# A change to a kernel

A Trainium2 kernel in raw Bass. Each change is traced through the code before it is run; then its result is given, and at the end why.

## The kernel

This version passes the check below. Lines that stand in the diff are not repeated here, as marked.

~~~python
from contextlib import ExitStack
import concourse.bass as bass
from concourse import mybir
F32 = mybir.dt.float32
F32R = mybir.dt.float32r
F16 = mybir.dt.float16
I32 = mybir.dt.int32
U32 = mybir.dt.uint32
ALU = mybir.AluOpType
# ... lines 10 to 15 stand in the diff
def plan(table_rows):
    nt = len(table_rows)
    least = min(table_rows)
    small = [f for f in range(nt) if table_rows[f] == least]
    onehot = sorted(small[-(ONEHOT - 1):] + small[:1])
    runs = []
    for n in range(nt + 1):
        if n - 1 in onehot:
            continue
        if runs and runs[-1][-1] == n - 1 and len(runs[-1]) < MAX_ROUND:
            runs[-1].append(n)
        else:
            runs.append([n])
    return onehot, runs
def pair_weight_pieces(nv, half, per_chunk):
    def triu(n, m):
        return n * nv - n * (n + 1) // 2 + m - n - 1
    pieces = []
    for m in range(nv - 1):
        pieces.append((triu(m, m + 1), min(half, nv - 1 - m), m // per_chunk, m % per_chunk * half, 1))
    for n in range(half):
        m = nv - half + n
        while m < nv:
            cnt = min(nv - m, per_chunk - m % per_chunk)
            pieces.append((triu(n, m), cnt, m // per_chunk, m % per_chunk * half + n + nv - m - 1, half - 1))
            m += cnt
    return pieces
def dlrm_tower(nc, r_dense, ids, tables, W1, b1, W2, b2, W3, out):
    B, NT = ids.shape
    D = r_dense.shape[1]
    F1, F2 = W1.shape[1], W2.shape[1]
    NV = NT + 1
    HALF = (NV - 1) // 2
    PAIRS = NV * HALF
    TILES = B // P
    UNITS = TILES // 2
    Q = 2 * P
    NJ, NI = 4, P // 4
    HI = NI // 2
    F1C, F2C = F1 // P, F2 // P
    PC = -(-PAIRS // P)
    MC = NV // PC
    KP = MC * HALF
    WIDE = NV + HALF
    onehot, rounds = plan([t.shape[0] for t in tables])
    NR = len(rounds)
    flat = [n for r in rounds for n in r]
    place = {n: i for i, n in enumerate(flat)}
    V = tables[onehot[0]].shape[0]
    CH = 8
    VP = V // CH
    assert VP * CH == V and VP <= P and V <= 2048 and D == P and UNITS % 2 == 0 and NR % 2 == 1
    assert NV % 2 == 1 and MC * PC == NV and KP <= P and HI * NV <= 512
    w1_pieces = pair_weight_pieces(NV, HALF, MC)
    SHUFFLED = 16 * NJ * PC
# ... lines 71 to 76 stand in the diff
            return ctx.enter_context(nc.sbuf_tensor(name, shape, dt))
        def psum(name, shape, dt):
            return ctx.enter_context(nc.psum_tensor(name, shape, dt))
        def sem(name):
            return ctx.enter_context(nc.semaphore(name))
        T = sb("T", [P, 2, Q, NV], F32)
        tab_hi = sb("tab_hi", [P, ONEHOT, CH, D], F32R)
        tab_lo = sb("tab_lo", [P, ONEHOT, CH, D], F32R)
        hot = sb("hot", [P, 2, CH, Q], F32R)
        rows = sb("rows", [P, 2, len(flat), D], F32)
        gram = sb("gram", [P, NV, Q // NJ], F32)
        pairs = sb("pairs", [P, 2, PC, Q], F32)
        w1 = sb("w1", [P, PC + 1, F1], F32)
        w2 = sb("w2", [P, F1C, F2], F32)
        w3 = sb("w3", [P, F2C], F32)
        bias1 = sb("bias1", [P, F1C], F32)
        bias2 = sb("bias2", [P, F2C], F32)
        h1 = sb("h1", [P, F1C, Q], F32)
        h2 = sb("h2", [P, F2C, 2, P], F32)
# ... lines 96 to 119 stand in the diff
        shuffled = [sem(f"shuffled{i}") for i in range(2)]
        dots_last_stored = [sem(f"dots_last_stored{l}") for l in range(2)]
        shuffled_last = [sem(f"shuffled_last{l}") for l in range(2)]
        stored = sem("stored")
# ... lines 124 to 140 stand in the diff
        look_free = sem("look_free")
        gram_done = sem("gram_done")
        gram_free = sem("gram_free")
        l1_done = sem("l1_done")
        h1_ready = sem("h1_ready")
        l2_done = sem("l2_done")
        h2_ready = sem("h2_ready")
        l3_done = sem("l3_done")
        y_ready = sem("y_ready")
        ids_v = ids.rearrange("(p t) f -> p t f", p=P)
        dense_v = r_dense.rearrange("(p t) d -> p t d", p=P)
        T_tile = [[T[:, par].rearrange("p (j l i) n -> p l n j i", j=NJ, l=2)[:, l] for l in range(2)]
                  for par in range(2)]
        QJ = Q // NJ
        def tile_of(it, a, l):
            return 4 * it + 2 * a + l
        def ids_bank(u):
            banks = [mlp_ps[:, 0].rearrange("p f q -> p (f q)"), mlp_ps[:, 1].rearrange("p f q -> p (f q)"),
                     look_ps[:, 0], look_ps[:, 1]]
            return banks[u // 2][:, u % 2 * Q:(u % 2 + 1) * Q]
        turns = [[("turn", l, r) for r in range(NR)] for l in range(2)]
        looks = [("look", k) for k in range(ONEHOT)]
        EARLY = ONEHOT // 2
        START = looks[:EARLY] + turns[0] + looks[EARLY:]
        SECOND = [turns[1][0], looks[NR], turns[1][1], turns[1][2], *looks[NR + 1:ONEHOT - 1], *turns[1][3:],
                  looks[ONEHOT - 1]]
# ... lines 167 to 186 stand in the diff
        @block.sync
        def _(sp):
            def load_idx(it, a, l):
                t, s = tile_of(it, a, l), (2 * a + l) % 4
                sp.dma_start(idx[:, s, :], ids_v[:, bass.ds(t, 1), :].rearrange("p a f -> p (a f)")
                             ).then_inc(idx_landed[s], 16)
            def load_dense(it, a, l):
                t = tile_of(it, a, l)
                sp.dma_start(rows[:, l, place[0], :], dense_v[:, bass.ds(t, 1), :].rearrange("p a d -> p (a d)")
                             ).then_inc(dense_landed[l], 16)
            def load_raw(k):
                if k >= RAWS:
                    sp.wait_ge(lo_ready, k - RAWS + 1)
                sp.dma_start(raw[k % RAWS], tables[onehot[k]].rearrange("(p c) d -> p (c d)", c=CH)
                             ).then_inc(raw_landed[k % RAWS], 16)
            def load_weights():
                for w_row, cnt, c, r, step in w1_pieces:
                    sp.dma_start(w1[r:r + step * (cnt - 1) + 1:step, c, :], W1[w_row:w_row + cnt, :]
                                 ).then_inc(weights_landed, 16)
                sp.dma_start(w1[:, PC, :], W1[PAIRS:PAIRS + D, :]).then_inc(weights_landed, 16)
                sp.dma_start(w2[:], W2.rearrange("(c p) f -> p c f", p=P)).then_inc(weights_landed, 16)
                with nc.allow_non_contiguous_dma(reason="a few hundred words"):
# ... lines 209 to 215 stand in the diff
                    if not last:
                        sp.wait_ge(turned, 2 * NR + NR * (tile_of(it, a, l) + 1))
                        load_dense(it, a + 1, l)
                        if l == 0:
                            load_idx(it, a + 1, 1)
                    if l == 0 and weights:
                        load_weights()
                if last:
                    for l in range(2):
                        shuffle_last(l)
                    return
                sp.wait_ge(gram_free, 2 + 4 * (2 * it + a + 1))
                rows_v = dots[a % 2].rearrange("j (m n i) -> (j m) n i", m=NI, n=WIDE)
                sp.dma_start(rows_v[:, 0:NV, :], gram[:]).then_inc(dots_stored, 16)
                sp.dma_start(rows_v[:, NV:WIDE, :], gram[:, 0:HALF]).then_inc(dots_stored, 16)
                sp.wait_ge(dots_stored, 32 * (2 * it + a + 1))
                for c in range(PC):
                    first, step = MC * c * WIDE + MC * c + 1, WIDE + 1
                    for j in range(NJ):
                        src = dots[a % 2, j, first * QJ:(first + MC * step) * QJ].rearrange("(m x) -> m x", m=MC)
                        sp.dma_start(pairs[0:KP, a % 2, c, j * QJ:(j + 1) * QJ],
                                     src[:, 0:HALF * QJ].rearrange("m (k i) -> m k i", i=QJ)
                                     ).then_inc(shuffled[a % 2], 16)
            def shuffle_last(l):
                sp.wait_ge(gram_free, 2 + 2 * (TILES - 1 + l))
                dst = dots_last[l, 0:NV].rearrange("m n (j i) -> j m n i", j=NJ)
                for j in range(NJ):
                    sp.dma_start(dst[j], gram_last[l][32 * j:32 * j + NV]).then_inc(dots_last_stored[l], 16)
                sp.wait_ge(dots_last_stored[l], 16 * NJ)
                flat_dots = dots_last[l].rearrange("m n s -> (m n s)")
                for c in range(PC):
                    first, step = MC * c * WIDE + MC * c + 1, WIDE + 1
                    src = flat_dots[first * P:(first + MC * step) * P].rearrange("(m x) -> m x", m=MC)
                    sp.dma_start(pairs[0:KP, 1, c, l * P:(l + 1) * P],
                                 src[:, 0:HALF * P].rearrange("m (k s) -> m k s", s=P)
# ... lines 251 to 268 stand in the diff
        @block.gpsimd
        def _(pool):
            nc.gpsimd.memset(ident[:], 0.0).then_inc(ident_zero, 1)
            pool.wait_ge(ident_zero, 1)
            nc.gpsimd.affine_select(out=ident[:], in_=ident[:], compare_op=ALU.not_equal, fill=1.0, base=0,
# ... lines 274 to 282 stand in the diff
                pool.wait_ge(turned, NR * (t + 1))
                pool.sem_inc(tiles_begun, 1)
                for r in range(NR):
                    for n in rounds[r]:
                        if n == 0:
                            continue
                        pool.indirect_dma_start(
                            rows[:, l, place[n], :], None, tables[n - 1],
                            bass.IndirectOffsetOnAxis(ap=idx[:, s, n - 1:n].bitcast(U32), axis=0),
                        ).then_inc(rows_landed[l][r], 16)
            with pool.Fori(0, UNITS // 2) as it:
                for a in range(2):
                    for l in range(2):
# ... lines 296 to 310 stand in the diff
                    dve.wait_ge(hi_ready, k - 1)
                nc.vector.tensor_scalar(top[k % 2].bitcast(I32), raw[k % RAWS].bitcast(I32), -(1 << LOW_BITS), None,
                                        ALU.bitwise_and).then_inc(top_ready, 1)
# ... lines 314 to 326 stand in the diff
                for h in range(2):
                    dve.wait_ge(gram_done, 2 * tile_of(it, a, l) + h + 1)
                    i0 = l * NI + h * HI
                    nc.vector.tensor_copy(
                        gram[:, :, i0:i0 + HI],
                        gram_ps[:, h, 0:HI * NV].rearrange("p (i n) -> p n i", n=NV)).then_inc(gram_free, 1)
            def gram_last_out(l):
                for h in range(2):
                    dve.wait_ge(gram_done, 2 * (TILES - 2 + l) + h + 1)
                    dots_v = gram_ps[:, h, 0:HI * NV].rearrange("p (i n) -> p n i", n=NV)
# ... lines 337 to 389 stand in the diff
                act.wait_ge(l1_done, 2 * (2 * it + a) + half + 1)
                for f in range(half * F1C // 2, (half + 1) * F1C // 2):
                    nc.scalar.activation(h1[:, f], mlp_ps[:, half, f % 2], ACT.Relu, bias=bias1[:, f:f + 1]
                                         ).then_inc(h1_ready, 1)
            def h2_out(it, a):
                act.wait_ge(l2_done, 2 * it + a + 1)
                for f in range(F2C):
                    nc.scalar.activation(h2[:, f].rearrange("p l (j i) -> p j l i", j=NJ),
                                         mlp_ps[:, 0, f].rearrange("p (j l i) -> p j l i", j=NJ, l=2),
                                         ACT.Relu, bias=bias2[:, f:f + 1]
                                         ).then_inc(h2_ready, 1)
            def y_out(it, a):
                act.wait_ge(l3_done, 2 * it + a + 1)
                nc.scalar.copy(y[:, bass.ds(tile_of(it, a, 0), 2)], mlp_ps[:, 1, 0, 0:2]).then_inc(y_ready, 1)
            def unit(it, a, order, layer1=True, layer2=True):
                for r in range(NR):
                    if order is ORDER:
                        turn_out(it, a, 0, r, r + 1, order)
                        if layer2 and r == NR - 2:
# ... lines 409 to 426 stand in the diff
                    hot_out(0, 0, k - 1, START)
                if k == EARLY:
                    turn_out(0, 0, 0, 0, NR, START)
            hot_out(0, 0, ONEHOT - 1, START)
            unit(0, 0, FIRST, layer1=False, layer2=False)
            unit(0, 1, ORDER, layer2=False)
            with act.Fori(1, UNITS // 2 - 1) as it:
                unit(it, 0, ORDER)
                unit(it, 1, ORDER)
            end = UNITS // 2 - 1
            unit(end, 0, ORDER)
            turn_out(end, 1, 0, 0, NR - 1, LAST)
            h2_out(end, -1)
# ... lines 440 to 452 stand in the diff
                    for f in range(half * F1C // 2, (half + 1) * F1C // 2):
                        nc.scalar.activation(h1[:, f, l * P:(l + 1) * P], last_l1(l, f), ACT.Relu,
                                             bias=bias1[:, f:f + 1]).then_inc(h1_ready, 1)
                act.wait_ge(l2_done, UNITS + l)
                for f in range(F2C):
                    nc.scalar.activation(h2[:, f, l], last_l2(l, f), ACT.Relu, bias=bias2[:, f:f + 1]
                                         ).then_inc(h2_ready, 1)
                act.wait_ge(l3_done, UNITS + l)
                nc.scalar.copy(y[:, TILES - 2 + l:TILES - 1 + l], last_l3(l)).then_inc(y_ready, 1)
# ... lines 462 to 486 stand in the diff
                use = 2 * it + a + 1
                for r in range(first_round, end_round):
                    if 0 in rounds[r]:
# ... lines 490 to 502 stand in the diff
                        for j in range(NJ):
                            q = (j * 2 + l) * NI + h * HI + i
                            mm = pe.matmul(gram_ps[32 * j:32 * j + NV, h, i * NV:(i + 1) * NV],
                                           T[:, a % 2, q, :], T[:, a % 2, q, 0:NV], start=True, stop=True)
                    mm.then_inc(gram_done, 1)
            def layer1(it, a, first, end):
                for i in range(first, end):
                    f, c = i // (PC + 1), i % (PC + 1)
                    if i == 0:
                        pe.wait_ge(weights_landed, WEIGHTS)
                        pe.wait_ge(shuffled[a % 2], SHUFFLED * (it + a // 2 + 1))
                    kk = P if c == PC else KP
                    rhs = T[:, a % 2, :, 0] if c == PC else pairs[:kk, a % 2, c]
                    mm = pe.matmul(mlp_ps[:, f * 2 // F1C, f % 2], w1[:kk, c, f * P:(f + 1) * P], rhs,
                                   start=(c == 0), stop=(c == PC))
                    if c == PC and f % 2 == 1:
                        mm.then_inc(l1_done, 1)
            def layer2(it, a, first, end):
                for i in range(first, end):
                    f, c = i // F1C, i % F1C
                    if i == 0:
                        pe.wait_ge(h1_ready, F1C * (2 * it + a + 1))
                    mm = pe.matmul(mlp_ps[:, 0, f], w2[:, c, f * P:(f + 1) * P], h1[:, c],
                                   start=(c == 0), stop=(c == F1C - 1))
                    if i == F2C * F1C - 1:
                        mm.then_inc(l2_done, 1)
            def layer3(it, a):
                pe.wait_ge(h2_ready, F2C * (2 * it + a + 1))
                for l in range(2):
                    for c in range(F2C):
                        mm = pe.matmul(mlp_ps[:, 1, 0, l:l + 1], h2[:, c, l], w3[:, c:c + 1],
                                       start=(c == 0), stop=(c == F2C - 1))
                mm.then_inc(l3_done, 1)
            def unit(it, a, order, mlp1=True, mlp2=True):
                def look(k):
                    lookup(it, a + 1, k, order, (it, a))
                for r in range(NR):
                    if order is ORDER:
                        turn(it, a, 0, r, r + 1, order)
                        if mlp2 and r < NR - 1:
                            layer2(it, a - 2, L2_CUT[r], L2_CUT[r + 1])
                        if mlp2 and r == NR - 1:
                            layer3(it, a - 2)
                        look(r)
                if order is ORDER:
                    products(it, a, 0, turns[0][-1], order)
                else:
                    products(it, a, 0, START[-1], START)
                    for r in range(NR):
                        look(r)
                for r in range(NR):
                    turn(it, a, 1, r, r + 1, order)
                    if mlp1:
                        layer1(it, a - 1, L1_CUT[r], L1_CUT[r + 1])
                    if r == 0:
                        look(NR)
                    if r == 2:
                        for k in range(NR + 1, ONEHOT - 1):
                            look(k)
                products(it, a, 1, turns[1][-1], order)
                look(ONEHOT - 1)
            L2_CUT = [r * F2C * F1C // (NR - 1) for r in range(NR)]
            L1_CUT = [r * F1C * (PC + 1) // NR for r in range(NR + 1)]
            pe.wait_ge(ident_ready, 1)
            pe.wait_ge(ids_hot_ready, 3)
            for t in range(TILES):
                mm = pe.transpose(ids_bank(t // 2)[:, (t % 2) * P:(t % 2 + 1) * P],
# ... lines 570 to 579 stand in the diff
                lookup(0, 0, k, START, (0, 0))
            unit(0, 0, FIRST, mlp1=False, mlp2=False)
            unit(0, 1, ORDER, mlp2=False)
            with pe.Fori(1, UNITS // 2 - 1) as it:
                unit(it, 0, ORDER)
                unit(it, 1, ORDER)
            end = UNITS // 2 - 1
            unit(end, 0, ORDER)
            for r in range(NR - 1):
                turn(end, 1, 0, r, r + 1, LAST)
                layer2(end, -1, L2_CUT[r], L2_CUT[r + 1])
            turn(end, 1, 0, NR - 1, NR, LAST)
# ... lines 592 to 606 stand in the diff
                dense = T[:, 1].rearrange("p (j l i) n -> p l j i n", j=NJ, l=2)[:, l, :, :, 0]
                for f in range(F1C):
                    for c in range(PC + 1):
                        kk = P if c == PC else KP
                        mm = pe.matmul(last_l1(l, f), w1[:kk, c, f * P:(f + 1) * P],
                                       dense if c == PC else pairs[:kk, 1, c, l * P:(l + 1) * P],
                                       start=(c == 0), stop=(c == PC))
                    if f % 2 == 1:
                        mm.then_inc(l1_done, 1)
                for f in range(F2C):
                    for c in range(F1C):
                        if f == 0:
                            pe.wait_ge(h1_ready, F1C * (UNITS - 1 + l) + c + 1)
                        mm = pe.matmul(last_l2(l, f), w2[:, c, f * P:(f + 1) * P], h1[:, c, l * P:(l + 1) * P],
                                       start=(c == 0), stop=(c == F1C - 1))
                mm.then_inc(l2_done, 1)
                pe.wait_ge(h2_ready, F2C * (UNITS + l))
                for c in range(F2C):
                    mm = pe.matmul(last_l3(l), h2[:, c, l], w3[:, c:c + 1], start=(c == 0), stop=(c == F2C - 1))
                mm.then_inc(l3_done, 1)
_INS = ['r_dense', 'ids'] + [f'tbl_{i}' for i in range(26)] + ['W_top1', 'b_top1', 'W_top2', 'b_top2', 'W_top3']
def kernel(**inputs):
    import numpy as _np
    import concourse.bacc as _bacc
    from concourse import mybir as _mybir
    from concourse.bass_utils import run_bass_kernel_spmd as _run
    nc = _bacc.Bacc("TRN2", target_bir_lowering=False, num_devices=1)
    arrays, args = {}, []
    for name in _INS:
        a = _np.ascontiguousarray(inputs[name])
        arrays[f"in_{name}_dram"] = a
        args.append(nc.dram_tensor(f"in_{name}_dram", a.shape, _mybir.dt.from_np(a.dtype), kind="ExternalInput").ap())
    out = nc.dram_tensor("out_0_dram", (inputs['r_dense'].shape[0], 1), _mybir.dt.float32, kind="ExternalOutput").ap()
    dlrm_tower(nc, args[0], args[1], args[2:28], *args[28:33], out)
    r = _run(nc, [arrays], core_ids=[0])
    return r.results[0]["out_0_dram"]
~~~

## The check

Each version is built for the chip and then run in the instruction-level simulator with its race detector on. The run must end, and the outputs must be finite and agree with the reference within bounds. A version can fail by a data race, a semaphore race, a deadlock, NaN or inf, wrong values, a read of memory that it has not written, or a refusal by the build. The simulator fills memory that was never written with NaN and refuses most reads of bytes that still belong to an earlier tile.

## Change 1, to the kernel above

~~~diff
--- before.py
+++ after.py
@@ -10,6 +10,7 @@
 ACT = mybir.ActivationFunctionType
 P = 128
 ONEHOT = 8
+RING = 4
 RAWS = 4
 MAX_ROUND = 4
 LOW_BITS = 12
@@ -71,6 +72,7 @@
     SHUFFLED_LAST = 16 * PC
     WEIGHTS = 16 * (len(w1_pieces) + 5)
     dots = nc.dram_tensor("dots", (2, NJ, NI * WIDE * Q // NJ), F32, kind="Internal").ap()
+    ids_rows = nc.dram_tensor("ids_rows", (UNITS, ONEHOT, Q), F16, kind="Internal").ap()
     dots_last = nc.dram_tensor("dots_last", (2, NV + 1, WIDE, P), F32, kind="Internal").ap()
     with ExitStack() as ctx:
         def sb(name, shape, dt):
@@ -96,24 +98,26 @@
         y = sb("y", [P, TILES], F32)
         ids_all = sb("ids_all", [P, TILES, NT], I32)
         ids_hot = sb("ids_hot", [P, ONEHOT * (TILES - 1) + P], F32)
-        ids_t = sb("ids_t", [P, UNITS + 1, Q], F16)
+        ids_near = sb("ids_near", [P, 2, ONEHOT, Q], F16)
         idx = sb("idx", [P, 4, NT], I32)
         ident = sb("ident", [P, P], F32)
         row_no = sb("row_no", [P, CH], F32)
-        pick = sb("pick", [P, ONEHOT, P], F16)
         stage = T[:, 1].rearrange("p q n -> p (q n)")
         raw = [stage[:VP, i * CH * D:(i + 1) * CH * D] for i in range(RAWS)]
         top = [stage[:VP, (RAWS + i) * CH * D:(RAWS + i + 1) * CH * D] for i in range(2)]
+        ids_t = pairs[:].rearrange("p a c q -> p (a c q)").bitcast(F16)[0:ONEHOT, 0:UNITS * Q].rearrange(
+            "p (u q) -> p u q", u=UNITS)
         gram_last = [rows[:, l].rearrange("p n d -> p (n d)")[:, 0:WIDE * NI].rearrange(
             "p (n i) -> p n i", n=WIDE) for l in range(2)]
-        look_ps = psum("look_ps", [P, 2, 512], F32)
-        ids_ps = psum("ids_ps", [P, 2, 512], F32)
+        look_ps = psum("look_ps", [P, RING, 512], F32)
         gram_ps = psum("gram_ps", [P, 2, 512], F32)
         mlp_ps = psum("mlp_ps", [P, 2, 2, Q], F32)
         idx_landed = [sem(f"idx_landed{i}") for i in range(4)]
         dense_landed = [sem(f"dense_landed{i}") for i in range(2)]
         rows_landed = [[sem(f"rows_landed{i}_{r}") for r in range(NR)] for i in range(2)]
         ids_landed = sem("ids_landed")
+        ids_rows_stored = sem("ids_rows_stored")
+        ids_near_landed = [sem(f"ids_near_landed{i}") for i in range(2)]
         raw_landed = [sem(f"raw_landed{i}") for i in range(RAWS)]
         weights_landed = sem("weights_landed")
         dots_stored = sem("dots_stored")
@@ -124,17 +128,13 @@
         tiles_begun = sem("tiles_begun")
         ident_zero = sem("ident_zero")
         ident_ready = sem("ident_ready")
-        pick_zero = sem("pick_zero")
-        pick_ready = sem("pick_ready")
         row_no_ready = sem("row_no_ready")
         ids_hot_ready = sem("ids_hot_ready")
-        ids_t_zero = sem("ids_t_zero")
         ids_turned = sem("ids_turned")
         ids_t_ready = sem("ids_t_ready")
         top_ready = sem("top_ready")
         hi_ready = sem("hi_ready")
         lo_ready = sem("lo_ready")
-        ids_spread = sem("ids_spread")
         hot_ready = sem("hot_ready")
         hot_looked = sem("hot_looked")
         turned = sem("turned")
@@ -167,20 +167,20 @@
         FIRST = looks[:NR] + SECOND
         ORDER = [key for r in range(NR) for key in (turns[0][r], looks[r])] + SECOND
         LAST = turns[0] + turns[1]
-        assert len(START) + len(FIRST) == ONEHOT + len(ORDER) and len(ORDER) % 2 == 0 and ONEHOT % 2 == 0
+        assert len(START) + len(FIRST) == ONEHOT + len(ORDER) and 2 * len(ORDER) % RING == 0 and ONEHOT % 2 == 0
         def use_of(it, a, key, order):
             if order is START:
                 return START.index(key)
             if order is FIRST:
                 return len(START) + FIRST.index(key)
             return ONEHOT + len(ORDER) * (2 * it + a) + order.index(key)
-        def bank_of(key, order):
-            return use_of(0, 0, key, order) % 2
+        def bank_of(a, key, order):
+            return use_of(0, a, key, order) % RING
         def last_l1(l, f):
             bank = (mlp_ps[:, f // 2].rearrange("p f q -> p (f q)") if l == 0 else look_ps[:, f // 2])
             return bank[:, f % 2 * P:(f % 2 + 1) * P]
         def last_l2(l, f):
-            return ids_ps[:, l, f * P:(f + 1) * P]
+            return look_ps[:, 2 + l, f * P:(f + 1) * P]
         def last_l3(l):
             return last_l1(l, 0)[:, 0:1]
         block = ctx.enter_context(nc.Block())
@@ -209,7 +209,13 @@
                     sp.dma_start(w3[:], W3.rearrange("(c p) o -> p (c o)", p=P)).then_inc(weights_landed, 16)
                     sp.dma_start(bias1[:], b1.rearrange("(c p) -> p c", p=P)).then_inc(weights_landed, 16)
                     sp.dma_start(bias2[:], b2.rearrange("(c p) -> p c", p=P)).then_inc(weights_landed, 16)
-            def unit(it, a, last=False, weights=False):
+            def load_ids_near(it, a):
+                sp.dma_start(ids_near[:, a % 2], ids_rows[bass.ds(2 * it + a, 1)].rearrange("u k q -> u (k q)")
+                             .to_broadcast([P, ONEHOT * Q])).then_inc(ids_near_landed[a % 2], 16)
+            def unit(it, a, last=False, weights=False, ids_ahead=True):
+                if ids_ahead:
+                    sp.wait_ge(hot_ready, ONEHOT * (2 * it + a + 1))
+                    load_ids_near(it, a + 2)
                 if not last:
                     load_idx(it, a + 1, 0)
                 for l in range(2):
@@ -251,18 +257,25 @@
                                  ).then_inc(shuffled_last[l], 16)
             load_idx(0, 0, 0)
             sp.dma_start(ids_all[:], ids_v).then_inc(ids_landed, 16)
-            load_raw(0)
-            load_raw(1)
+            for k in range(RAWS):
+                load_raw(k)
             load_idx(0, 0, 1)
+            sp.wait_ge(ids_t_ready, UNITS)
+            sp.dma_start(ids_rows.rearrange("u k q -> k u q"), ids_t).then_inc(ids_rows_stored, 16)
             load_dense(0, 0, 0)
             load_dense(0, 0, 1)
-            for k in range(2, ONEHOT):
+            sp.wait_ge(ids_rows_stored, 16)
+            load_ids_near(0, 0)
+            load_ids_near(0, 1)
+            for k in range(RAWS, ONEHOT):
                 load_raw(k)
             unit(0, 0, weights=True)
-            with sp.Fori(0, UNITS // 2 - 1) as it:
+            unit(0, 1)
+            with sp.Fori(1, UNITS // 2 - 1) as it:
+                unit(it, 0)
                 unit(it, 1)
-                unit(it, 2)
-            unit(UNITS // 2 - 1, 1, last=True)
+            unit(UNITS // 2 - 1, 0, ids_ahead=False)
+            unit(UNITS // 2 - 1, 1, last=True, ids_ahead=False)
             sp.wait_ge(y_ready, UNITS + 1)
             sp.dma_start(out.rearrange("(p t) o -> p (t o)", p=P), y[:]).then_inc(stored, 16)
             sp.wait_ge(stored, 16)
@@ -274,9 +287,6 @@
                                     pattern=[[-1, P]], channel_multiplier=1).then_inc(ident_ready, 1)
             nc.gpsimd.iota(row_no[:], pattern=[[1, CH]], base=0, channel_multiplier=CH,
                            allow_small_or_imprecise_dtypes=True).then_inc(row_no_ready, 1)
-            pool.wait_ge(pick_zero, 1)
-            nc.gpsimd.affine_select(out=pick[:], in_=pick[:], compare_op=ALU.not_equal, fill=1.0, base=0,
-                                    pattern=[[-1, ONEHOT], [0, P]], channel_multiplier=1).then_inc(pick_ready, 1)
             def gather(it, a, l):
                 t, s = tile_of(it, a, l), (2 * a + l) % 4
                 pool.wait_ge(idx_landed[s], 16 * (it + (2 * a + l) // 4 + 1))
@@ -296,15 +306,13 @@
                         gather(it, a, l)
         @block.vector
         def _(dve):
-            nc.vector.memset(pick[:], 0.0).then_inc(pick_zero, 1)
-            for h in range(2):
-                nc.vector.memset(gram_ps[:, h, :], 0.0).then_inc(gram_free, 1)
-            nc.vector.memset(ids_t[:], 0.0).then_inc(ids_t_zero, 1)
             nc.vector.memset(ids_hot[:, ONEHOT * TILES:], 0.0).then_inc(ids_hot_ready, 1)
             dve.wait_ge(ids_landed, 16)
             ids_hot_v = ids_hot[:, 0:ONEHOT * TILES].rearrange("p (t k) -> p t k", k=ONEHOT)
             nc.vector.tensor_copy(ids_hot_v[:, :, 0:1], ids_all[:, :, onehot[0]:onehot[0] + 1]).then_inc(ids_hot_ready, 1)
             nc.vector.tensor_copy(ids_hot_v[:, :, 1:], ids_all[:, :, onehot[1]:onehot[-1] + 1]).then_inc(ids_hot_ready, 1)
+            for h in range(2):
+                nc.vector.memset(gram_ps[:, h, :], 0.0).then_inc(gram_free, 1)
             def split(k):
                 dve.wait_ge(raw_landed[k % RAWS], 16 * (k // RAWS + 1))
                 if k >= 2:
@@ -314,13 +322,15 @@
                 dve.wait_ge(top_ready, k + 1)
                 nc.vector.tensor_tensor(tab_lo[:VP, k].rearrange("p c d -> p (c d)"), raw[k % RAWS], top[k % 2],
                                         ALU.subtract).then_inc(lo_ready, 1)
-            def compare(g, k):
-                dve.wait_ge(ids_spread, g + 1)
+            def compare(it, a, k):
+                g = ONEHOT * (2 * it + a) + k
+                dve.wait_ge(ids_near_landed[a % 2], 16 * (it + a // 2 + 1))
                 if not (isinstance(g, int) and g < 2):
                     dve.wait_ge(hot_looked, g - 1)
-                nc.vector.tensor_tensor(
-                    hot[:VP, k % 2], ids_ps[:VP, k % 2, 0:Q].unsqueeze(1).to_broadcast([VP, CH, Q]),
-                    row_no[:VP, :].unsqueeze(2).to_broadcast([VP, CH, Q]), ALU.is_equal).then_inc(hot_ready, 1)
+                for c in range(CH):
+                    eq = nc.vector.tensor_scalar(hot[:VP, k % 2, c], ids_near[:VP, a % 2, k], row_no[:VP, c:c + 1],
+                                                 None, ALU.is_equal)
+                eq.then_inc(hot_ready, 1)
             def gram_out(it, a, l):
                 if l == 0 and not (isinstance(it, int) and (it, a) == (0, 0)):
                     dve.wait_ge(dots_stored, 32 * (2 * it + a))
@@ -337,53 +347,55 @@
                     nc.vector.tensor_copy(gram_last[l][:, 0:NV, h * HI:(h + 1) * HI], dots_v)
                     nc.vector.tensor_copy(gram_last[l][:, NV:WIDE, h * HI:(h + 1) * HI], dots_v[:, 0:HALF]
                                           ).then_inc(gram_free, 1)
-            def unit(it, a):
-                g = ONEHOT * (2 * it + a + 1)
+            def unit(it, a, ahead=True):
                 for k in range(2, NR + 2):
-                    compare(g + k, k)
+                    compare(it, a + 1, k)
                 gram_out(it, a, 0)
-                for k in range(NR + 2, ONEHOT + 1):
-                    compare(g + k, k)
+                for k in range(NR + 2, ONEHOT):
+                    compare(it, a + 1, k)
+                if ahead:
+                    compare(it, a + 2, 0)
                 gram_out(it, a, 1)
-                compare(g + ONEHOT + 1, ONEHOT + 1)
-            split(0)
-            split(1)
+                if ahead:
+                    compare(it, a + 2, 1)
+            for k in range(RAWS):
+                split(k)
             dve.wait_ge(row_no_ready, 1)
-            compare(0, 0)
-            compare(1, 1)
-            for k in range(2, ONEHOT):
-                split(k)
-                compare(k, k)
-            compare(ONEHOT, 0)
-            compare(ONEHOT + 1, 1)
+            for k in range(ONEHOT):
+                if k + RAWS < ONEHOT:
+                    split(k + RAWS)
+                compare(0, 0, k)
+            compare(0, 1, 0)
+            compare(0, 1, 1)
             unit(0, 0)
-            with dve.Fori(0, UNITS // 2 - 1) as it:
+            unit(0, 1)
+            with dve.Fori(1, UNITS // 2 - 1) as it:
+                unit(it, 0)
                 unit(it, 1)
-                unit(it, 2)
+            unit(UNITS // 2 - 1, 0, ahead=False)
             for l in range(2):
                 gram_last_out(l)
         @block.scalar
         def _(act):
-            nc.scalar.nop().then_inc(look_free, 2)
-            act.wait_ge(ids_t_zero, 1)
-            ids_t_v = ids_t[:].rearrange("p u (j l i) -> p u l j i", j=NJ, l=2)
+            nc.scalar.nop().then_inc(look_free, RING)
+            ids_t_v = ids_t.rearrange("p u (j l i) -> p u l j i", j=NJ, l=2)
             for u in range(UNITS):
                 act.wait_ge(ids_turned, u // 2 + 1)
-                nc.scalar.copy(ids_t_v[0:ONEHOT, u], ids_bank(u)[0:ONEHOT].rearrange("p (l j i) -> p l j i", l=2, j=NJ)
+                nc.scalar.copy(ids_t_v[:, u], ids_bank(u)[0:ONEHOT].rearrange("p (l j i) -> p l j i", l=2, j=NJ)
                                ).then_inc(ids_t_ready, 1)
             def hi_out(k):
                 act.wait_ge(top_ready, k + 1)
                 nc.scalar.copy(tab_hi[:VP, k].rearrange("p c d -> p (c d)"), top[k % 2]).then_inc(hi_ready, 1)
-            def hot_out(it, a, k, order):
+            def hot_out(it, a, k, order, user=0):
                 act.wait_ge(hot_looked, ONEHOT * (2 * it + a) + k + 1)
-                nc.scalar.copy(T[:, a % 2, :, onehot[k] + 1], look_ps[:, bank_of(("look", k), order), 0:Q]
+                nc.scalar.copy(T[:, a % 2, :, onehot[k] + 1], look_ps[:, bank_of(user, ("look", k), order), 0:Q]
                                ).then_inc(look_free, 1)
             def turn_out(it, a, l, first_round, end_round, order):
                 for r in range(first_round, end_round):
                     n, cnt = rounds[r][0], len(rounds[r])
                     act.wait_ge(turned, 2 * NR + NR * tile_of(it, a, l) + r + 1)
                     nc.scalar.copy(T_tile[a % 2][l][:, n:n + cnt],
-                                   look_ps[:, bank_of(("turn", l, r), order), 0:cnt * P].rearrange(
+                                   look_ps[:, bank_of(a, ("turn", l, r), order), 0:cnt * P].rearrange(
                                        "p (n j i) -> p n j i", n=cnt, j=NJ)).then_inc(look_free, 1)
             def h1_out(it, a, half):
                 act.wait_ge(weights_landed, WEIGHTS)
@@ -409,18 +421,18 @@
                             h2_out(it, a - 2)
                         if layer2 and r == NR - 1:
                             y_out(it, a - 2)
-                    hot_out(it, a + 1, r, order)
+                    hot_out(it, a + 1, r, order, a)
                 turn_out(it, a, 1, 0, 1, order)
-                hot_out(it, a + 1, NR, order)
+                hot_out(it, a + 1, NR, order, a)
                 turn_out(it, a, 1, 1, 3, order)
                 if layer1:
                     h1_out(it, a - 1, 0)
                 for k in range(NR + 1, ONEHOT - 1):
-                    hot_out(it, a + 1, k, order)
+                    hot_out(it, a + 1, k, order, a)
                 turn_out(it, a, 1, 3, NR, order)
                 if layer1:
                     h1_out(it, a - 1, 1)
-                hot_out(it, a + 1, ONEHOT - 1, order)
+                hot_out(it, a + 1, ONEHOT - 1, order, a)
             for k in range(ONEHOT):
                 hi_out(k)
                 if k >= 1:
@@ -440,13 +452,10 @@
             turn_out(end, 1, 0, NR - 1, NR, LAST)
             y_out(end, -1)
             h1_out(end, 0, 0)
-            turn_out(end, 1, 1, 0, 1, LAST)
             h1_out(end, 0, 1)
-            turn_out(end, 1, 1, 1, 3, LAST)
+            turn_out(end, 1, 1, 0, NR, LAST)
             h2_out(end, 0)
-            turn_out(end, 1, 1, 3, 4, LAST)
             y_out(end, 0)
-            turn_out(end, 1, 1, 4, NR, LAST)
             for l in range(2):
                 for half in range(2):
                     act.wait_ge(l1_done, 2 * (UNITS - 1) + 2 * l + half + 1)
@@ -462,25 +471,15 @@
         @block.tensor
         def _(pe):
             nc.tensor.nop().then_inc(turned, 2 * NR)
-            def spread(it, a, k):
-                pe.matmul(ids_ps[:, k % 2, 0:Q], pick[:, k], ids_t[:, unit_no(it, a)], start=True, stop=True
-                          ).then_inc(ids_spread, 1)
-            def unit_no(it, a):
-                return 2 * it + a
             def lookup(it, a, k, order, users):
-                g = ONEHOT * (2 * it + a) + k
-                pe.wait_ge(hot_ready, g + 1)
-                if k + 2 < ONEHOT:
-                    spread(it, a, k + 2)
-                else:
-                    spread(it, a + 1, k + 2 - ONEHOT)
+                pe.wait_ge(hot_ready, ONEHOT * (2 * it + a) + k + 1)
                 if order is START:
                     pe.wait_ge(hi_ready, k + 1)
                     pe.wait_ge(lo_ready, k + 1)
                 pe.wait_ge(look_free, use_of(*users, ("look", k), order) + 1)
                 for c in range(CH):
                     for half, w in enumerate((tab_hi, tab_lo)):
-                        mm = pe.matmul(look_ps[:, bank_of(("look", k), order), 0:Q], w[:VP, k, c], hot[:VP, k % 2, c],
+                        mm = pe.matmul(look_ps[:, bank_of(users[1], ("look", k), order), 0:Q], w[:VP, k, c], hot[:VP, k % 2, c],
                                        start=(c == 0 and half == 0), stop=(c == CH - 1 and half == 1))
                 mm.then_inc(hot_looked, 1)
             def turn(it, a, l, first_round, end_round, order):
@@ -490,13 +489,13 @@
                         pe.wait_ge(dense_landed[l], 16 * use)
                     pe.wait_ge(rows_landed[l][r], 16 * (len(rounds[r]) - (0 in rounds[r])) * use)
                     pe.wait_ge(look_free, use_of(it, a, ("turn", l, r), order) + 1)
-                    bank = bank_of(("turn", l, r), order)
+                    bank = bank_of(a, ("turn", l, r), order)
                     for i, n in enumerate(rounds[r]):
                         mm = pe.transpose(look_ps[:, bank, i * P:(i + 1) * P], rows[:, l, place[n], :], ident[:])
                     mm.then_inc(turned, 1)
             def products(it, a, l, last_use, order):
                 t = tile_of(it, a, l)
-                pe.wait_ge(look_free, 2 + use_of(it, a, last_use, order) + 1)
+                pe.wait_ge(look_free, RING + use_of(it, a, last_use, order) + 1)
                 for h in range(2):
                     pe.wait_ge(gram_free, 2 * t + h + 1)
                     for i in range(HI):
@@ -570,10 +569,7 @@
                                   ids_hot[:, t * ONEHOT:t * ONEHOT + P], ident[:])
                 if t % 4 == 3:
                     mm.then_inc(ids_turned, 1)
-            pe.wait_ge(pick_ready, 1)
             pe.wait_ge(ids_t_ready, UNITS)
-            spread(0, 0, 0)
-            spread(0, 0, 1)
             for k in range(ONEHOT):
                 if k == EARLY:
                     turn(0, 0, 0, 0, NR, START)
@@ -592,15 +588,13 @@
             layer3(end, -1)
             products(end, 1, 0, turns[0][-1], LAST)
             layer1(end, 0, 0, F1C * (PC + 1) // 2)
-            turn(end, 1, 1, 0, 1, LAST)
             pe.wait_ge(y_ready, UNITS - 2)
             layer1(end, 0, F1C * (PC + 1) // 2, F1C * (PC + 1))
-            turn(end, 1, 1, 1, 3, LAST)
-            layer2(end, 0, 0, F2C * F1C)
-            turn(end, 1, 1, 3, 4, LAST)
+            turn(end, 1, 1, 0, NR, LAST)
+            layer2(end, 0, 0, F1C)
+            products(end, 1, 1, turns[1][-1], LAST)
+            layer2(end, 0, F1C, F2C * F1C)
             layer3(end, 0)
-            turn(end, 1, 1, 4, NR, LAST)
-            products(end, 1, 1, turns[1][-1], LAST)
             for l in range(2):
                 pe.wait_ge(shuffled_last[l], SHUFFLED_LAST)
                 pe.wait_ge(y_ready, UNITS - 1)
~~~

### Trace

1. Hunks in order.
   - Adds `RING = 4`.
   - Adds DRAM `ids_rows` (UNITS, 8, 256) in F16.
   - Adds SBUF `ids_near`, drops `pick`, and makes `ids_t` a view of `pairs`.
   - Replaces `look_ps` (2 banks) and `ids_ps` (2 banks) by `look_ps` with 4 banks, and adds `ids_rows_stored` and `ids_near_landed`.
   - Removes the semaphores for pick, spread and the ids zeroing.
   - `bank_of` takes `a` and goes modulo 4; `last_l2` moves to `look_ps` banks 2 and 3.
   - Sync: `load_ids_near`, `ids_ahead`, a new prologue order, units peeled differently.
   - Pool: the pick block is removed.
   - Vector: the `gram_ps` memsets move later; `compare` becomes eight `tensor_scalar` per key; the prologue order of `split` and `compare` changes.
   - Scalar: `look_free` starts at RING; `hot_out` gains `user`; the tail is reordered.
   - Tensor: `spread` is removed, banks come from the ring, the tail is reordered.

2. PSUM: `look_ps` takes 4 banks and `gram_ps` 2. `mlp_ps` takes 2·2·256·4 = 4096 B, which is 2 banks. The total is 8, so it fits.

3. SBUF: `ids_near` is 2·8·256·2 = 8192 B. With 27 vectors, and UNITS at most 8 because `ids_bank` has four banks of two, the removed `ids_t` held up to 4608 B and `pick` 2048 B. The growth is small. The view of `pairs` needs UNITS·256 ≤ 2048 F16; `pairs` holds 2·3·256 F32, which is 3072 F16. It fits.

4. Is the broadcast load legal with a destination of [128, 8, 256] and a source of [128, 2048]? The kernel already copies [9, 13, 64] into `pairs[0:KP, ...]` of shape [117, 64], so equal counts in different shapes do build. Both sides are F16, so there is no cast, as an SP-issued DMA requires.

5. Ring arithmetic. The literals `turn_out(..., 3, 4)` and `(4, NR)`, with the odd NR, fit NR = 5. Then START has 13 uses, FIRST 13 and ORDER 18; 13 + 13 = 8 + 18, and 36 % 4 = 0. Use n waits `look_free` ≥ n + 1, with 4 granted first, so it needs the release of use n − 4. That is the previous holder of the same bank. `products` waits RING + use + 1, which is the release of that very use. `hot_out(..., user=a)` and `users[1]` name the same bank.

6. `ids_near` slots. Unit u uses slot u % 2 and count 16·(u // 2 + 1). `load_ids_near(it, a + 2)` is issued after `hot_ready` ≥ 8·(u + 1), when all compares of unit u have read the slot. Sync loads units 0 and 1 in the prologue, then u + 2 from every unit but the last two. Each slot has its own semaphore and one load in flight. The counts agree.

7. `ids_t` over `pairs`: ACT writes it, Sync waits `ids_t_ready` UNITS, stores, and waits `ids_rows_stored` 16 before any shuffle into `pairs` is issued. Ordered.

8. `compare`: eight `tensor_scalar` instructions write `hot[:VP, k % 2, c]`, and only the last increments. The Trainium skill's PSUM page states that the VectorE queue is strict FIFO, so the last one's completion stands for all eight. The scalar `row_no` is F32 and [P, 1] per `c`.

9. Vector prologue. Can its new order run? It is now:
   - `for k in range(RAWS): split(k)`, so splits 0, 1, 2, 3;
   - `dve.wait_ge(row_no_ready, 1)`;
   - `for k in range(ONEHOT)`: first `split(k + RAWS)` while k + 4 < 8, then `compare(0, 0, k)`.

   The first trip therefore issues `split(4)` before `compare(0, 0, 0)`. `split` holds `if k >= 2:` and `dve.wait_ge(hi_ready, k - 1)`. So split 2 needs `hi_ready` ≥ 1, split 3 needs 2, and split 4 needs 3.

10. Who supplies `hi_ready`? Only `hi_out`, one per key, on ACT: `nc.scalar.copy(tab_hi[...], top[k % 2]).then_inc(hi_ready, 1)`. The ACT loop is `for k in range(ONEHOT): hi_out(k)`, then `if k >= 1: hot_out(0, 0, k - 1, START)`. By trips:
    - k = 0: `hi_out(0)`, `hi_ready` = 1;
    - k = 1: `hi_out(1)`, `hi_ready` = 2, then `hot_out(0, 0, 0)`, which runs `act.wait_ge(hot_looked, 1)`;
    - k = 2: `hi_out(2)`, reached only after that wait.

11. Do splits 0 to 3 pass? Sync issues `load_raw(0)` to `load_raw(3)` without waiting on `lo_ready`. ACT's earlier ids copies need `ids_turned`. The PE gives that after `ids_hot_ready` 3, which the vector engine raises before any split. Split 2 finds `hi_ready` 1 and split 3 finds 2. They pass.

12. Does `split(4)` pass? Its data arrives: `load_raw(4)` waits `lo_ready` ≥ 1, which is met. It then needs `hi_ready` ≥ 3, so `hi_out(2)`, so ACT past `hot_looked` ≥ 1. `hot_looked` is raised only by `lookup`. The first one runs `pe.wait_ge(hot_ready, ONEHOT * (2 * it + a) + k + 1)`, that is 1. `hot_ready` is raised only by `compare`, and `compare(0, 0, 0)` stands behind `split(4)` on the vector engine.

    The cycle is: DVE `split(4)` waits for ACT `hi_out(2)`; ACT waits in `hot_out(0, 0, 0)` for PE `lookup(0)`; the PE waits for DVE `compare(0, 0, 0)`, behind `split(4)`. The old prologue ran compares 0 and 1 before split 2, and each later compare directly after its split, so this wait never stood ahead of the first compare.

13. Could anything break the cycle? `hi_ready` has no initial grant in the printed lines; only `look_free`, `turned` and `gram_free` receive one. Each engine's stream is in order, and the three waits are semaphore waits. Timing cannot change this.

14. The tail, briefly. On the PE, `layer2(end, 0, 0, F1C)` precedes `products(end, 1, 1, ...)`, and ACT runs `turn_out(end, 1, 1, 0, NR, LAST)` before `h2_out(end, 0)`, so no cycle shows there. `last_l1` for l = 1 and `last_l2` share `look_ps`, after `products` has waited for the last turn's release. The tail is not reached in any case.

15. Weighing. Slots, banks, ring counts and aliases hold on the printed lines. The prologue deadlock is certain on every schedule and comes before any output is computed. A build refusal over the size-changing `bitcast(F16)` is an earlier possibility, and nothing printed points to it. The forecast is a hang at the fifth `split`, with DVE, ACT and PE waiting on each other.

Verdict before the run: it deadlocks (chance of passing: 3 in 100).

### Result

The version deadlocked.

~~~text
DeadlockException: Deadlock detected!
simulate(): machine quiescent with 27 timeline(s) still parked — deadlock:
  core 0 I-1323: parked on SemWait { wait: SyncWait { sync_type: semaphore, id: 144, ant_name: Some("hot_looked"), wait_mode: sem_ge_imm, wait_value: Some(1), wait_reg: None }, receive_overhead_ns: 8 }
  core 0 I-1792: parked on SemWait { wait: SyncWait { sync_type: semaphore, id: 143, ant_name: Some("hot_ready"), wait_mode: sem_ge_imm, wait_value: Some(1), wait_reg: None }, receive_overhead_ns: 12 }
  core 0 I-5054: parked on SemWait { wait: SyncWait { sync_type: semaphore, id: 102, ant_name: Some("idx_landed2"), wait_mode: sem_ge_reg, wait_value: None, wait_reg: Some("Pool_tmp_375") }, receive_overhead_ns: 8 }
[cut]
~~~

## Trying a fix

Step 12 found this cycle. In the message, I-1323 is parked on `hot_looked` 1, the ACT wait, and I-1792 on `hot_ready` 1, the PE wait; the vector wait is cut. The repair tried here puts `compare(0, 0, k)` before `split(k + RAWS)`.

~~~diff
--- before.py
+++ after.py
@@ -363,7 +363,7 @@
             dve.wait_ge(row_no_ready, 1)
             for k in range(ONEHOT):
+                compare(0, 0, k)
                 if k + RAWS < ONEHOT:
                     split(k + RAWS)
-                compare(0, 0, k)
             compare(0, 1, 0)
             compare(0, 1, 1)
~~~

`split(k + 4)` needs `hi_out(k + 2)`, which stands behind `hot_out(0, 0, k)` and so behind `compare(0, 0, k)`, now issued first. For split 7, the START turns need only lookup 3 and releases already reachable. Waits, counts and space stay unchanged. The remaining risk is a fault the hang hid: the broadcast load, the `pairs` alias, or the reordered tail. Their printed orderings hold, so a pass is likely. Chance of passing: 85 in 100.

The patched version passed the check.

The run confirms that the swapped order ends the hang and that the version computes right values in the simulator; the patched version was not run on a chip. It cures the fault, giving up only the issue of split k + 4 ahead of compare k; each split still precedes its own compare. The forecast's "need only lookup 3" is false: `turn` also waits on `rows_landed` and `dense_landed`. Reordering the ACT prologue was another place to mend.

## Why change 1 failed

The code alone decides it: an engine runs its stream in order, so a wait whose count depends on a later instruction of the same stream can never be met. `top` has two slots, which ties split k + 4 to `hi_out(k + 2)` and, by ACT's alternation, to compare k. The old prologue kept each compare k ahead of split k + 4. A chip would hang too: the Trainium skill's page on debugging hangs lists unsatisfiable semaphore waits as a cause (not run).

The trace in hindsight. Step 12 decided it, with steps 9 to 11 giving the counts. Step 5 infers NR = 5 from tail literals; the table sizes are not printed. Step 8 reads the strict FIFO queue as completion order for eight `tensor_scalar` instructions; the page states FIFO for the queue, so this is an inference, and the simulator pass settles nothing about a chip. The open doubt in step 15 closes: the build accepted `bitcast(F16)`, since the simulation ran. The pass of the patched version also shows that the step 14 tail runs to its end in the simulator.

To carry over. When a change reorders one engine's stream, such as running splits ahead of compares, recount every wait that moved against the order in which the other engines raise its semaphore, and follow what those engines wait for in turn.
